# A change to a kernel

A Trainium2 kernel in raw Bass. Each change is traced through the code before it is run; then its result is given, and at the end why.

## The inputs

From the reference program:

~~~python
kernel_name = 'mk_gnn_preln_d1_gnn_r8_5211be'
_drawn_inputs = setup_inputs
def setup_inputs(seed: int=0):
    np.random.seed(seed)
    _w = jnp.asarray
    def _rec_inputs():
        import jax
        import jax.numpy as jnp
        _gk = jax.random.key(seed)
        x = -0.000202 + 1 * jax.random.normal(jax.random.fold_in(_gk, 1), (12500, 64), jnp.float32)
        src = jax.random.randint(jax.random.fold_in(_gk, 2), (400000,), 0, 12500, jnp.int32)
        dst = jax.random.randint(jax.random.fold_in(_gk, 3), (400000,), 0, 12500, jnp.int32)
        _o = jnp.argsort(dst, stable=True)
        src = src[_o]
        dst = dst[_o]
        edge_weight1 = 9.9816e-05 + 0.999782 * jax.random.normal(jax.random.fold_in(_gk, 12), (400000, 1), jnp.float32)
        return (x, src, dst, edge_weight1)
    x, src, dst, edge_weight1 = _rec_inputs()
    def _L0_gnn_setup():
        import jax, jax.numpy as jnp
        import numpy as np
        N = 12500
        E = 156250
        H = 64
        T = 2
        def _gru_cell(inp, h, Wih, bih, Whh, bhh):
            gi = inp @ Wih.T + bih
            gh = h @ Whh.T + bhh
            i_r, i_z, i_n = jnp.split(gi, 3, axis=1)
            h_r, h_z, h_n = jnp.split(gh, 3, axis=1)
            r = jax.nn.sigmoid(i_r + h_r)
            z = jax.nn.sigmoid(i_z + h_z)
            n = jnp.tanh(i_n + r * h_n)
            return (1.0 - z) * n + z * h
        key = jax.random.key(seed)
        ks = jax.random.split(key, 10)
        s = 0.1
        return {'x': jax.random.normal(ks[0], (N, H), dtype=jnp.float32), 'edge_index': jax.random.randint(ks[1], (2, E), 0, N, dtype=jnp.int64), 'edge_attr': jax.random.normal(ks[2], (E, 1), dtype=jnp.float32), 'msg_W': jax.random.normal(ks[3], (T, H, 2 * H + 1), dtype=jnp.float32) * s, 'msg_b': jax.random.normal(ks[4], (T, H), dtype=jnp.float32) * s, 'gru_Wih': jax.random.normal(ks[5], (T, 3 * H, H), dtype=jnp.float32) * s, 'gru_bih': jax.random.normal(ks[6], (T, 3 * H), dtype=jnp.float32) * s, 'gru_Whh': jax.random.normal(ks[7], (T, 3 * H, H), dtype=jnp.float32) * s, 'gru_bhh': jax.random.normal(ks[8], (T, 3 * H), dtype=jnp.float32) * s}
    _L0_gnn_all = _L0_gnn_setup()
    _L0_gnn_in = {k: v for k, v in _L0_gnn_all.items() if k in ('msg_W', 'msg_b', 'gru_Wih', 'gru_bih', 'gru_Whh', 'gru_bhh')}
    del _L0_gnn_all
    return {'x': x, 'src': src, 'dst': dst, 'edge_weight1': edge_weight1, 'L0_gnn_msg_W': _L0_gnn_in['msg_W'], 'L0_gnn_msg_b': _L0_gnn_in['msg_b'], 'L0_gnn_gru_Wih': _L0_gnn_in['gru_Wih'], 'L0_gnn_gru_bih': _L0_gnn_in['gru_bih'], 'L0_gnn_gru_Whh': _L0_gnn_in['gru_Whh'], 'L0_gnn_gru_bhh': _L0_gnn_in['gru_bhh']}
def setup_inputs(seed=0):
    import zlib
    import numpy as np
    out = dict(_drawn_inputs(seed))
    spreads = {}
    factors = {}
    for name, (base, spread) in spreads.items():
        noise = np.random.default_rng([zlib.crc32(name.encode()), seed]).standard_normal(out[name].shape)
        drawn = base * np.exp(spread * noise) if base else spread * noise
        out[name] = jnp.asarray(drawn.astype(out[name].dtype))
    for name, factor in factors.items():
        out[name] = (out[name] * factor).astype(out[name].dtype)
    return out
~~~

## The kernel

This version passes the check below. Parts that the changes do not touch are left out, as marked.

~~~python
from contextlib import ExitStack
import concourse.bass as bass
from concourse import mybir
P = 128
F32 = mybir.dt.float32
F16 = mybir.dt.float16
BF16 = mybir.dt.bfloat16
I32 = mybir.dt.int32
I16 = mybir.dt.int16
U8 = mybir.dt.uint8
ALU = mybir.AluOpType
ACT = mybir.ActivationFunctionType
AX = mybir.AxisListType
EPS = 1e-5
SLOTS = 64
# ... lines 16 to 24 left out
        self.engine, self.sem, self.at = engine, sem, 0
# ... lines 26 to 29 left out
def wait(engine, sem, value):
    if not isinstance(value, int) or value > 0:
        engine.wait_ge(sem, value)
# ... lines 33 to 43 left out
def tiles_per_chunk(tiles, nodes, node_tiles):
    edges = tiles * P
    fits = [k for k in range(1, tiles + 1)
            if tiles % k == 0 and k * P * nodes <= 0.8 * P * edges and k * P <= 0.52 * SLOTS * node_tiles]
# ... lines 48 to 50 left out
def along(t, n):
    return t.rearrange("p (a o) -> p a o", o=1).broadcast_to([t.shape[0], t.shape[1], n])
def across(t, n):
    return t.rearrange("p (o b) -> p o b", o=1).broadcast_to([t.shape[0], n, t.shape[1]])
def build(nc, x, src, dst, attr, msg_W, msg_b, Wih, bih, Whh, bhh, out):
    N, H = x.shape
# ... lines 57 to 61 left out
    ET = E // P
    CT = tiles_per_chunk(ET, N, NT)
    C = ET // CT
    TP = -(-CT // 2)
    RP = min(4, CT // 2)
    R0, R1 = CT // 2 * 2 - 2 * RP, CT // 2 * 2
    NG = -(-RP // 2)
    PIECES = [(p0, p1) for p0, p1 in ((-(-TP * k // 4), -(-TP * (k + 1) // 4)) for k in range(4)) if p1 > p0]
# ... lines 70 to 84 left out
    with ExitStack() as ctx:
# ... lines 86 to 89 left out
        def sb(name, shape, dt=F32, scope=ctx):
            return scope.enter_context(nc.sbuf_tensor(fresh(name), shape, dt))
        def ps(name, shape, dt=F32, scope=ctx):
            return scope.enter_context(nc.psum_tensor(fresh(name), shape, dt))
        def sem(name):
            return ctx.enter_context(nc.semaphore(name))
# ... lines 96 to 108 left out
        parts_dram = [dram(f"parts_dram{b}", [NP, 2 * H], F16) for b in range(2)]
        lanes_dram = dram("lanes_dram", [NT, NQ * QC * SLOTS], F16)
        h = sb("h", [P, NT, HA])
        ident = sb("ident", [P, P])
        earlier = sb("earlier", [P, P])
# ... lines 114 to 119 left out
        ones = sb("ones", [P, P])
        zeros = sb("zeros", [P, HA])
        wmsg = sb("wmsg", [H, ROUNDS, 2 * H + 2])
        wmsg_parts = sb("wmsg_parts", [H, ROUNDS, 2 * H])
        pick = sb("pick", [HA, 2])
        w_sum = sb("w_sum", [P, ROUNDS, G])
        w_node = sb("w_node", [HA, ROUNDS, 4 * H + G])
        iota = sb("iota", [P, P], F16)
        degree = sb("degree", [P, NT])
        at_slot = sb("at_slot", [P, NT, JP], I16)
        src_lane = at_slot[:].bitcast(F16)
        attr_slot = sb("attr_slot", [P, NT, JP])
        rows_now = sb("rows_now", [P, C, 2 * H], F16)
        first = sb("first", [1, C], I32)
        spans = sb("spans", [1, C], I32)
        misfit = sb("misfit", [1, 1], I32)
        padded = sem("padded")
        edges_in = sem("edges_in")
        const = sem("const")
        rows_in = sem("rows_in")
        inputs = sem("inputs")
        cleared = sem("cleared")
        var_ready = sem("var_ready")
        std_ready = sem("std_ready")
        turned = sem("turned")
        gate_w = sem("gate_w")
        biases = sem("biases")
        folded = sem("folded")
        fold_used = sem("fold_used")
        parts_ready = sem("parts_ready")
        dve_own = sem("dve_own")
        high_ready = sem("high_ready")
        rest_ready = sem("rest_ready")
        low_ready = sem("low_ready")
        parts_out = sem("parts_out")
        N_CONST, N_INPUTS, N_BIASES = 9, 16 * (2 + 2 * ROUNDS), 16 * 3 * ROUNDS
        loop_scope = ctx.enter_context(ExitStack())
        attr_e = sb("attr_e", [P, C, 2 * TP], scope=loop_scope)
# ... lines 158 to 164 stand in the diff
        dst_i = sb("dst_i", [P, C, CT], I32, scope=edge_scope)
        prep_scope = ctx.enter_context(ExitStack())
        wih = sb("wih", [H, 3, ROUNDS, H], scope=prep_scope)
        whh = sb("whh", [H, 3, ROUNDS, H], scope=prep_scope)
        wihT = sb("wihT", [H, ROUNDS, G], scope=prep_scope)
        bias = sb("bias", [HA, ROUNDS, 4 * H], scope=prep_scope)
        wide = sb("wide", [P, NT, H], scope=prep_scope)
        total, mean, var, std, newton, rstd = [sb(n, [P, NT], scope=prep_scope)
                                               for n in ("total", "mean", "var", "std", "newton", "rstd")]
        iota_i = sb("iota_i", [P, P], I32, scope=prep_scope)
        ps_a = ps("ps_a", [P, 512], scope=prep_scope)
        ps_b = ps("ps_b", [P, 512], scope=prep_scope)
        with nc.Block() as block:
            @block.sync
            def _(sp):
                with nc.allow_non_contiguous_dma(reason="small weights"):
                    sp.wait_ge(padded, 1)
                    sp.dma_start(h[:, 0:NT - 1, 0:H],
                                 x[0:(NT - 1) * P, :].rearrange("(t p) f -> p t f", p=P)).then_inc(rows_in, 16)
                    sp.dma_start(h[0:TAIL, NT - 1, 0:H], x[(NT - 1) * P:N, :]).then_inc(rows_in, 16)
                    sp.dma_start(dst_i[:], dst.rearrange("(c p t) -> p c t", p=P, t=CT)).then_inc(edges_in, 16)
                    sp.dma_start(src_i[:], src.rearrange("(c p t) -> p c t", p=P, t=CT)).then_inc(edges_in, 16)
                    sp.dma_start(attr_e[:, :, 0:CT], attr.rearrange("(c p t) o -> p c (t o)", p=P, t=CT)).then_inc(edges_in, 16)
                    sp.wait_ge(edges_in, 48)
            @block.gpsimd
            def _(pool):
                nc.gpsimd.memset(h[:, NT - 1, 0:H], 0.0).then_inc(padded, 1)
                nc.gpsimd.iota(lane_no_i[:], pattern=[[0, 1]], base=0, channel_multiplier=1).then_inc(const, 1)
                nc.gpsimd.iota(iota_i[:], pattern=[[1, P]], base=0, channel_multiplier=0).then_inc(const, 1)
                nc.gpsimd.memset(zeros[:], 0.0).then_inc(const, 1)
                nc.gpsimd.memset(ones[:], 1.0).then_inc(const, 1)
                pool.wait_ge(const, 4)
                nc.gpsimd.affine_select(out=ident[:], in_=ones[:], compare_op=ALU.is_equal, fill=0.0, base=0,
                                        pattern=[[-1, P]], channel_multiplier=1).then_inc(const, 1)
                nc.gpsimd.affine_select(out=earlier[:], in_=ones[:], compare_op=ALU.is_gt, fill=0.0, base=0,
                                        pattern=[[-1, P]], channel_multiplier=1).then_inc(const, 1)
                nc.gpsimd.affine_select(out=later[:], in_=ones[:], compare_op=ALU.is_gt, fill=0.0, base=0,
                                        pattern=[[1, P]], channel_multiplier=-1).then_inc(const, 1)
# ... lines 203 to 248 left out
            def _(dve):
                step = Chain(dve, dve_own)
                rows = h[:, :, 0:H]
                def per_row(t):
                    return t[:].rearrange("p (t o) -> p t o", o=1).broadcast_to([P, NT, H])
# ... lines 254 to 261 left out
                step(nc.vector.tensor_reduce(total[:], rows, AX.X, ALU.add))
                step(nc.vector.tensor_scalar(mean[:], total[:], 1.0 / H, None, ALU.mult))
                step(nc.vector.tensor_tensor(rows, rows, per_row(mean), ALU.subtract))
                step(nc.vector.tensor_tensor(wide[:], rows, rows, ALU.mult))
                step(nc.vector.tensor_reduce(total[:], wide[:], AX.X, ALU.add))
                nc.vector.tensor_scalar(var[:], total[:], 1.0 / H, EPS, ALU.mult, ALU.add).then_inc(var_ready, 1)
                dve.wait_ge(std_ready, 1)
                step(nc.vector.reciprocal(newton[:], std[:]))
                step(nc.vector.tensor_tensor(newton[:], newton[:], var[:], ALU.mult))
                step(nc.vector.tensor_tensor(newton[:], newton[:], std[:], ALU.add))
                step(nc.vector.tensor_scalar(newton[:], newton[:], 0.5, None, ALU.mult))
                step(nc.vector.reciprocal(rstd[:], newton[:]))
                step(nc.vector.tensor_tensor(rows, rows, per_row(rstd), ALU.mult))
# ... lines 275 to 277 left out
                nc.vector.tensor_scalar(wmsg_parts[:, :, H:2 * H], wmsg[:, :, 0:H], 1.0 / LO, None,
                                        ALU.mult).then_inc(parts_ready, 1)
                dve.wait_ge(gate_w, 3 * ROUNDS)
                dve.wait_ge(biases, N_BIASES)
                for r in range(ROUNDS):
                    step(nc.vector.tensor_tensor(w_node[:, r, 0:4 * H], w_node[:, r, 0:4 * H], bias[:, r, :], ALU.add))
                    dve.wait_ge(folded, r + 1)
                    nc.vector.tensor_copy(w_sum[:, r, :], ps_a[:, 0:G]).then_inc(fold_used, 1)
                    nc.vector.scalar_tensor_tensor(out=w_node[:, r, 0:G], in0=ps_b[0:HA, 0:G], scalar=pick[:, 0:1],
                                                   in1=w_node[:, r, 0:G], op0=ALU.mult, op1=ALU.add).then_inc(fold_used, 1)
                    nc.vector.tensor_scalar(w_node[:, r, 4 * H:4 * H + G], ps_b[0:HA, 0:G], pick[:, 1:2], None,
                                            ALU.mult).then_inc(fold_used, 1)
        prep_scope.close()
        part_i = sb("part_i", [P, C, CT], I32, scope=edge_scope)
        lane_f = sb("lane_f", [P, C, CT], scope=edge_scope)
        CE = C + C % 2
        tile_T = sb("tile_T", [P, CT, CE], F16, scope=edge_scope)
        twins_T = (lane_f[:].rearrange("p c t -> p (c t)").bitcast(F16)[:, 0:CT * CE]
                   .rearrange("p (t c) -> p t c", t=CT))
        alike = sb("alike", [P, CT, CE], F16, scope=edge_scope)
# ... lines 298 to 306 left out
        with nc.Block() as block:
# ... lines 308 to 321 left out
                sp.wait_ge(parts_out, 16)
            @block.tensor
            def _(te):
                te.wait_ge(firstf_ready, 1)
                nc.tensor.matmul(ps_first[:, 0:C], ones[0:1, :], firstf[:], start=True, stop=True).then_inc(first_ps, 1)
            @block.vector
            def _(dve):
                step = Chain(dve, dve_edges)
                dve.wait_ge(edges_in, 48)
                step(nc.vector.tensor_copy(firstf[:], dst_i[0:1, :, 0]))
                step(nc.vector.tensor_scalar(firstf[:], firstf[:], float(NP - P), 0.0, ALU.min, ALU.max))
                nc.vector.tensor_copy(first[:], firstf[:]).then_inc(firstf_ready, 1)
                dve.wait_ge(firstf_ready, 1)
                step(nc.vector.tensor_scalar(lastf[:], firstf[:], float(2 * P - 1), None, ALU.add))
                step(nc.vector.tensor_copy(spans[:], lastf[:]))
                step(nc.vector.tensor_scalar(spans[:], spans[:], 7, None, ALU.arith_shift_right))
                dve.wait_ge(first_ps, 1)
                step(nc.vector.tensor_copy(first_all[:], ps_first[:, 0:C]))
                step(nc.vector.tensor_copy(lane_f[:], dst_i[:]))
                step(nc.vector.tensor_tensor(lane_f[:], lane_f[:], along(first_all[:], CT), ALU.subtract))
                step(nc.vector.tensor_reduce(stray[:, 0:1], lane_f[:], AX.XY, ALU.max))
                step(nc.vector.tensor_reduce(stray[:, 1:2], lane_f[:], AX.XY, ALU.min))
                step(nc.vector.tensor_scalar(part_i[:], src_i[:], P - 1, None, ALU.bitwise_and))
                if CT % 2:
                    step(nc.vector.memset(code[:, :, CT:], 0.0))
                    step(nc.vector.memset(attr_e[:, :, CT:], 0.0))
                    step(nc.vector.memset(tile_e[:, :, CT:], -1.0))
                step(nc.vector.tensor_scalar(lane_f[:], lane_f[:], 1.0, None, ALU.add))
                step(nc.vector.tensor_copy(code[:, :, 0:CT], part_i[:]))
                step(nc.vector.scalar_tensor_tensor(out=code[:, :, 0:CT], in0=code[:, :, 0:CT], scalar=float(P),
                                                    in1=lane_f[:], op0=ALU.mult, op1=ALU.add))
                step(nc.vector.tensor_scalar(part_i[:], src_i[:], 7, None, ALU.arith_shift_right))
                if C % 2:
                    step(nc.vector.memset(tile_T[:, :, C:], 0.0))
                step(nc.vector.tensor_copy(tile_T[:, :, 0:C], part_i[:].rearrange("p c t -> p t c")))
                step(nc.vector.tensor_copy(tile_e[:, :, 0:CT], part_i[:]))
                step(nc.vector.memset(twins_T, 0.0))
                for d in range(1, CT):
# ... lines 360 to 366 stand in the diff
        edge_scope.close()
        iota_tiles = sb("iota_tiles", [P, NT, 2], F16, scope=loop_scope)
        iota_slots = sb("iota_slots", [P, SLOTS, 2], F16, scope=loop_scope)
        below_big = sb("below_big", [P, 1], scope=loop_scope)
        lift = sb("lift", [P, P], F16, scope=loop_scope)
        unit16 = sb("unit16", [P, P], F16, scope=loop_scope)
        before16 = sb("before16", [P, P], F16, scope=loop_scope)
        pair = range(2)
        onehot = [sb(f"onehot{b}", [P, TP, NT, 2], F16, scope=loop_scope) for b in pair]
        slot1 = [sb(f"slot1{b}", [P, TP, SLOTS, 2], F16, scope=loop_scope) for b in pair]
# ... lines 377 to 383 stand in the diff
        ps_count_bank = [ps(f"ps_count{b}", [P, 512], scope=loop_scope) for b in pair]
        ps_slots_bank = [ps(f"ps_slots{b}", [P, 512], scope=loop_scope) for b in pair]
        ps_check = ps("ps_check", [P, 512], scope=loop_scope)
        ps_before = [t[:, 0:NT] for t in ps_before_bank]
        ps_count = [t[:, 0:4 * NT].rearrange("p (t s) -> p t s", t=4) for t in ps_count_bank]
        ps_slots = [t[:, 0:NT] for t in ps_slots_bank]
        mats = sem("mats")
        onehot_ready = sem("onehot_ready")
        onehot32_ready = sem("onehot32_ready")
        before_ps = sem("before_ps")
        before_ready = sem("before_ready")
        count_ps = sem("count_ps")
        top_ready = sem("top_ready")
        top_act = sem("top_act")
        rank_ready = sem("rank_ready")
        slot_ready = sem("slot_ready")
        made = sem("made")
        last_codes = sem("last_codes")
# ... lines 402 to 408 stand in the diff
            return (placed_vals[b][:, 2 * p0:2 * p1, v, :].rearrange("p (g k) s -> p g k s", k=2),
                    slot1[b][:, p0:p1, :, :].rearrange("p g s k -> p g k s"),
                    values[:, bass.ds(c, 1), 2 * p0:2 * p1].rearrange("p (o s) (g k) -> p (o g) k s", s=1, k=2)
                    .broadcast_to([P, p1 - p0, 2, SLOTS]))
        def more_after(c):
            return not (isinstance(c, int) and c == C - 1)
        def group(g):
            return range(R0 // 2 + 2 * g, min(R0 // 2 + 2 * g + 2, R1 // 2))
        with nc.Block() as block:
            @block.sync
            def _(sp):
                with sp.Fori(0, C) as c:
                    at = sp.value_load(first[0:1, bass.ds(c, 1)], min_val=0, max_val=NP - P)
                    sp.dma_start(rows_now[:, bass.ds(c, 1), :].rearrange("p o f -> p (o f)"),
                                 parts_dram[0][bass.ds(at, P), :]).then_inc(windows_in, 16)
                sp.wait_ge(windows_in, 16 * C)
            @block.tensor
            def _(te):
                te.wait_ge(mats, 4)
                def place(c, b):
                    te.wait_ge(onehot32_ready, c + 1)
                    wait(te, slots_kept, 2 * (c - 1))
                    for n, (p0, p1) in enumerate(PIECES):
                        if n < len(PIECES) - 1:
                            te.wait_ge(placed_ready, BY_POOL * c + 2 * n + 2)
                        else:
                            te.wait_ge(placed_ready, BY_POOL * (c + 1))
                            te.wait_ge(last_codes, c + 1)
                        for t in range(2 * p0, min(2 * p1, CT)):
                            last = nc.tensor.matmul(ps_slots[b][:], placed_vals[b][:, t, :, :].rearrange("p v s -> p (v s)"),
                                                    onehot32[b][:, t // 2, t % 2, :], start=(t == 0), stop=(t == CT - 1))
                    last.then_inc(slots_ps, 1)
# ... lines 441 to 446 stand in the diff
                    last.then_inc(before_ps, 1)
                count_lanes(0, 0)
                def body(c, b, half):
                    te.wait_ge(before_ready, c + 1)
                    for g in range(NG):
                        wait(te, top_act, c * NG + g - 1)
                        n = len(group(g)) * 2
                        out = ps_count[(b * NG + g) % 2][:, 0:n, :]
                        nc.tensor.matmul(out, unit16[:], across(lanes_before[b][:], n), start=True, stop=False)
                        nc.tensor.matmul(out, lift[:], onehot[b][:, group(g)[0]:group(g)[-1] + 1, :, :]
                                         .rearrange("p g s k -> p g k s"), start=False, stop=True).then_inc(count_ps, 1)
                    if more_after(c):
                        count_lanes(c + 1, 1 - b)
                    if past(c, 1):
                        place(c - 1, 1 - b)
                in_pairs(te, C - 1, body)
                body(C - 1, (C - 1) % 2, (C - 1) // 2)
                place(C - 1, (C - 1) % 2)
            @block.scalar
            def _(act):
                def keep(c, b, half):
                    act.wait_ge(slots_ps, c + 1)
                    lanes = slice(b * SLOTS, b * SLOTS + SLOTS)
                    plain(nc.scalar.activation(at_slot[lanes, :, bass.ds(half, 1)].rearrange("p s o -> p (s o)"),
                                               ps_slots[b][0:SLOTS, :], ACT.Copy)).then_inc(slots_kept, 1)
                    plain(nc.scalar.activation(attr_slot[lanes, :, bass.ds(half, 1)].rearrange("p s o -> p (s o)"),
                                               ps_slots[b][SLOTS:2 * SLOTS, :], ACT.Copy)).then_inc(slots_kept, 1)
                act.wait_ge(mats, 4)
# ... lines 475 to 481 stand in the diff
                    wait(act, rank_ready, c - 1)
                    for g in range(NG):
                        act.wait_ge(count_ps, c * NG + g + 1)
                        wait(act, top_act, c * NG)
                        for k in range(2 * len(group(g))):
                            t = 2 * group(g)[0] + k
                            last = nc.scalar.activation(ps_count[(b * NG + g) % 2][:, k, :], ps_count[(b * NG + g) % 2][:, k, :], ACT.Relu,
                                                        bias=below_big[:, 0:1], accum_out=top[b][:, t:t + 1])
                        last.then_inc(top_act, 1)
                    if more_after(c):
                        take_before(c + 1, 1 - b)
                    wait(act, slots_ps, c - 1)
                    nc.scalar.activation(onehot32[b][:], onehot[b][:].rearrange("p g s k -> p g k s"),
                                         ACT.Copy).then_inc(onehot32_ready, 1)
                    if past(c, 1):
                        keep(c - 1, 1 - b, half - 1 + b)
                in_pairs(act, C - 1, body)
                body(C - 1, (C - 1) % 2, (C - 1) // 2)
                keep(C - 1, (C - 1) % 2, (C - 1) // 2)
            @block.gpsimd
            def _(pool):
                def body(c, b, half):
                    pool.wait_ge(slot_ready, c + 1)
                    wait(pool, slots_ps, c - 1)
                    for p0, p1 in PIECES:
                        if p1 < TP:
                            plain(nc.gpsimd.tensor_tensor(*product(c, b, p0, p1, 0), ALU.mult)).then_inc(placed_ready, 1)
                        plain(nc.gpsimd.tensor_tensor(*product(c, b, p0, p1, 1), ALU.mult)).then_inc(placed_ready, 1)
                in_pairs(pool, C, body)
            @block.vector
            def _(dve):
                nc.vector.tensor_scalar(lift[:], ident[:], BIG, None, ALU.mult).then_inc(mats, 1)
# ... lines 514 to 524 stand in the diff
                    wait(dve, onehot32_ready, c - 1)
                    nc.vector.tensor_tensor(onehot[b][:],
                                            iota_tiles[:].rearrange("p (o s) k -> p o s k", o=1).broadcast_to([P, TP, NT, 2]),
                                            tile_e[:, bass.ds(c, 1), :].rearrange("p (o s) (g k) -> p (o g) s k", s=1, k=2)
# ... lines 529 to 557 stand in the diff
                        hot(c + 1, 1 - b)
                    ranks(c, b)
# ... lines 560 to 566 stand in the diff
        over = sb("over", [3, 4], scope=loop_scope)
        dve_check = sem("dve_check")
        over_ready = sem("over_ready")
        over_ps = sem("over_ps")
        with nc.Block() as block:
            @block.tensor
            def _(te):
                te.wait_ge(check_ready, 1)
                nc.tensor.transpose(ps_check[0:3, 0:P], check[:], ident[:]).then_inc(check_ps, 1)
                te.wait_ge(over_ready, 1)
                nc.tensor.matmul(ps_check[0:1, P:P + 1], over[:, 3:4], ones[0:3, 0:1], start=True, stop=True).then_inc(over_ps, 1)
# ... lines 578 to 584 stand in the diff
                dve.wait_ge(check_ps, 1)
                step(nc.vector.tensor_reduce(over[:, 2:3], ps_check[0:3, 0:P], AX.X, ALU.max))
                nc.vector.tensor_scalar(over[:, 3:4], over[:, 2:3], 0.0, None, ALU.is_gt).then_inc(over_ready, 1)
                dve.wait_ge(over_ps, 1)
                step(nc.vector.tensor_scalar(misfit[:], ps_check[0:1, P:P + 1], 1.0, None, ALU.min))
        loop_scope.close()
        windows_scope = ctx.enter_context(ExitStack())
        rows_next = sb("rows_next", [P, C, 2 * H], F16, scope=windows_scope)
        rows_of = (rows_now, rows_next)
        slot_scope = windows_scope.enter_context(ExitStack())
        dst_i16 = sb("dst_i16", [P, NT, JP], I16, scope=slot_scope)
        src_i16 = sb("src_i16", [P, NT, JP], I16, scope=slot_scope)
        dst_lane = sb("dst_lane", [P, J, NT], scope=slot_scope)
        lanes_T = [sb(f"lanes_T{b}", [NT, UJ * P], F16, scope=slot_scope) for b in pair]
        ps_lanes = [ps(f"ps_lanes{b}", [P, UJ * P], scope=slot_scope) for b in pair]
        unpacked = sem("unpacked")
        lanes_ps = sem("lanes_ps")
        lanes_ready = sem("lanes_ready")
        lanes_out = [sem(f"lanes_out{b}") for b in pair]
        dve_unpack = sem("dve_unpack")
        with nc.Block() as block:
            @block.vector
            def _(dve):
                step = Chain(dve, dve_unpack)
                step(nc.vector.tensor_scalar(at_slot[:], at_slot[:], -1.0, None, ALU.add))
                step(nc.vector.tensor_scalar(dst_i16[:].bitcast(I32), at_slot[:].bitcast(I32), (P - 1) * 0x10001, None,
                                             ALU.bitwise_and))
                nc.vector.tensor_copy(dst_lane[:], dst_i16[:, :, 0:J].rearrange("p s j -> p j s")).then_inc(unpacked, 1)
                step(nc.vector.tensor_scalar(src_i16[:].bitcast(I32), at_slot[:].bitcast(I32), 7, 0x1ff * 0x10001,
                                             ALU.arith_shift_right, ALU.bitwise_and))
                step(nc.vector.tensor_copy(src_lane, src_i16[:]))
            @block.tensor
            def _(te):
                te.wait_ge(unpacked, 1)
                for u in range(NU):
                    wait(te, lanes_ready, u - 1)
                    for k, j in enumerate(pairs_of(u)):
                        last = nc.tensor.transpose(ps_lanes[u % 2][0:NT, k * P:(k + 1) * P], dst_lane[:, j, :], ident[:])
                    last.then_inc(lanes_ps, 1)
# ... lines 624 to 631 left out
            def _(sp):
# ... lines 633 to 636 left out
                for b in pair:
# ... lines 638 to 647 left out
        def sums_round(r, scope):
            hcur, sumT, hT, gi, rz, tn, cand = gru_buffers(scope)
            lanes = [sb(f"lanes{q}", [P, QC * SLOTS], F16, scope=scope) for q in range(NQ)]
            dst1 = [sb(f"dst1{q}", [P, QC * SLOTS], F16, scope=scope) for q in range(NQ)]
            src1 = [sb(f"src1{q}", [P, UQ, P, UJ], F16, scope=scope) for q in range(NQ)]
            rows = [sb(f"rows{b}", [P, UJ, 2 * H], F16, scope=scope) for b in range(4)]
            x_rows = attr_slot[:].rearrange("p s j -> p (s j)")[:, 0:NT * H].rearrange("p (t f) -> p t f", t=NT)
            out_rows = [sb(f"out_rows{b}", [P, H], scope=scope) for b in range(2)]
            new_parts = [sb(f"new_parts{b}", [P, 2 * H], F16, scope=scope) for b in range(2)]
# ... lines 657 to 660 left out
            iota_units = sb("iota_units", [P, P, UJ], F16, scope=scope)
            nothing = sb("nothing", [P, P], F16, scope=scope)
# ... lines 663 to 682 left out
            def fetch_lanes(engine, s):
                for q in range(NQ):
                    wait(engine, dst1_ready, (s - 1) * NQ + q + 1)
                    n = min((q + 1) * QC, 2 * J) - q * QC
                    plain(engine.dma_start(lanes[q][:, 0:n * SLOTS],
                                           lanes_dram[bass.ds(s, 1), q * QC * SLOTS:(q * QC + n) * SLOTS]
                                           .broadcast_to([P, n * SLOTS]))).then_inc(lanes_in[q], 16)
            def done_with(s, q):
                return (s - 1) * NU + units_of(q)[-1] + 1
            with nc.Block() as block:
                @only(block.sync, TENSOR_PATH)
                def _(sp):
# ... lines 695 to 704 left out
                    with sp.Fori(0, C) as c:
                        at = sp.value_load(first[0:1, bass.ds(c, 1)], min_val=0, max_val=NP - P)
                        span = sp.value_load(spans[0:1, bass.ds(c, 1)], min_val=1, max_val=NT)
                        sp.wait_ge(new_stored, 16 * span)
                        sp.dma_start(rows_of[(r + 1) % 2][:, bass.ds(c, 1), :].rearrange("p o f -> p (o f)"),
                                     parts_dram[(r + 1) % 2][bass.ds(at, P), :]).then_inc(next_in, 16)
                    sp.wait_ge(next_in, 16 * C)
                @only(block.gpsimd, TENSOR_PATH)
                def _(pool):
                    def put_out(k, b, half, n=P):
                        pool.wait_ge(h_new, k + 1)
                        wait(pool, out_stored, 16 * k)
                        plain(nc.gpsimd.tensor_tensor(out_rows[b][0:n, :], x_rows[0:n, bass.ds(k, 1), :].rearrange("p o f -> p (o f)"),
                                                      h[0:n, bass.ds(k, 1), 0:H].rearrange("p o f -> p (o f)"),
                                                      ALU.add)).then_inc(out_ready, 1)
                        pool.wait_ge(out_ready, k + 1)
                        plain(pool.dma_start(out[bass.ds(k * P, n), :], out_rows[b][0:n, :])).then_inc(out_stored, 16)
# ... lines 722 to 727 left out
                    def split_attr(s, b):
# ... lines 729 to 731 left out
                        plain(nc.gpsimd.tensor_copy(attr_left[b][:], attr_slot[:, bass.ds(s, 1), 0:J]
# ... lines 733 to 744 left out
                    def store_rows(k, b):
                        pool.wait_ge(h_new, k + 1)
                        wait(pool, new_stored, 16 * k)
                        now = h[:, bass.ds(k, 1), 0:H].rearrange("p o f -> p (o f)")
# ... lines 749 to 753 left out
                        plain(nc.gpsimd.tensor_scalar(new_parts[b][:, H:2 * H], new_rest[:], LO, None, ALU.mult)).then_inc(new_low, 1)
                        pool.wait_ge(new_low, k + 1)
                        plain(pool.dma_start(parts_dram[(r + 1) % 2][bass.ds(k * P, P), :], new_parts[b][:])).then_inc(new_stored, 16)
# ... lines 757 to 769 left out
                def _(te):
                    def gather(s, u):
# ... lines 772 to 775 left out
                        for k, j in enumerate(pairs_of(u)):
                            for half in range(2):
                                c = 2 * j + half
                                if c < C:
                                    last = nc.tensor.matmul(
                                        ps_rows[u % 4][half * SLOTS:(half + 1) * SLOTS, k * 2 * H:(k + 1) * 2 * H],
                                        dst1[q][:, (c - q * QC) * SLOTS:(c - q * QC + 1) * SLOTS], rows_of[r % 2][:, c, :],
# ... lines 783 to 834 left out
                def _(act):
                    def take(s, u):
# ... lines 837 to 840 left out
                        if u == NU - 1 and C % 2:
                            if n > 1:
                                nc.scalar.activation(rows[u % 4][:, 0:n - 1, :], cut(ps_rows[u % 4][:])[:, 0:n - 1, :], ACT.Copy)
                            nc.scalar.activation(rows[u % 4][0:SLOTS, n - 1, :], cut(ps_rows[u % 4][:])[0:SLOTS, n - 1, :],
# ... lines 845 to 885 left out
                def _(dve):
                    def one_hots(s, q):
# ... lines 888 to 890 left out
                        nc.vector.tensor_scalar(dst1[q][:, 0:n * SLOTS], lanes[q][:, 0:n * SLOTS], lane_no[:, 0:1], None,
# ... lines 892 to 894 left out
                        nc.vector.tensor_tensor(src1[q][:, 0:len(units)],
                                                iota_units[:].rearrange("p (o l) k -> p o l k", o=1)
                                                .broadcast_to([P, len(units), P, UJ]),
                                                src_lane[:, bass.ds(s, 1), units[0] * UJ:(units[-1] + 1) * UJ]
                                                .rearrange("p (o l) (u k) -> p (o u) l k", l=1, k=UJ)
                                                .broadcast_to([P, len(units), P, UJ]),
                                                ALU.is_equal).then_inc(src1_ready, 1)
                    def current(k, b):
                        if r == 0:
                            dve.wait_ge(sums4_ready, k + 1)
                            plain(nc.vector.tensor_reduce(h[:, bass.ds(k, 1), H:H + 1],
                                                          sums4[b][:, 0:3].rearrange("p (o f) -> p o f", o=1),
                                                          AX.X, ALU.add)).then_inc(attr_sum, 1)
                            plain(nc.vector.tensor_copy(degree[:, bass.ds(k, 1)], sums4[b][:, 3:4])).then_inc(attr_sum, 1)
                            dve.wait_ge(attr_sum, 2 * k + 2)
                        wait(dve, turned, k - 1)
                        plain(nc.vector.tensor_copy(hcur[b][:].rearrange("p (o f) -> p o f", o=1),
                                                    h[:, bass.ds(k, 1), :])).then_inc(cur_ready, 1)
                    def gate_inputs(k, b):
# ... lines 914 to 916 left out
                        nc.vector.scalar_tensor_tensor(out=gi[b][:], in0=ps_gates[:, 4 * H:4 * H + G],
                                                       scalar=degree[:, bass.ds(k, 1)], in1=gi[b][:],
                                                       op0=ALU.mult, op1=ALU.add).then_inc(gi_ready, 1)
                    def tanh_inputs(k, b):
                        dve.wait_ge(rz_ready, k + 1)
                        nc.vector.tensor_tensor(tn[b][:], rz[b][:, 0:H], ps_gates[:, G:4 * H], ALU.mult).then_inc(tn_half, 1)
                        dve.wait_ge(tn_half, k + 1)
                        nc.vector.tensor_tensor(tn[b][:], tn[b][:], gi[b][:, 2 * H:G], ALU.add).then_inc(tn_ready, 1)
                    def mix(k, b):
# ... lines 926 to 928 left out
                        nc.vector.tensor_tensor(tn[b][:], tn[b][:], rz[b][:, H:2 * H], ALU.mult).then_inc(mixed, 1)
                        dve.wait_ge(mixed, 2 * k + 2)
                        nc.vector.tensor_tensor(h[:, bass.ds(k, 1), 0:H], tn[b][:].rearrange("p (o f) -> p o f", o=1),
                                                cand[b][:].rearrange("p (o f) -> p o f", o=1), ALU.add).then_inc(h_new, 1)
# ... lines 933 to 960 left out
        def general_round(r, scope):
# ... lines 962 to 969 left out
            before = sb("before", [P, HA], scope=scope)
            after = sb("after", [P, HA], scope=scope)
# ... lines 972 to 993 left out
            with nc.Block() as block:
                @only(block.sync, GENERAL_PATH)
                def _(sp):
                    with nc.allow_non_contiguous_dma(reason="rows of nodes"):
# ... lines 998 to 1001 left out
                        sp.dma_start(sums_dram.rearrange("(t p) f -> p t f", p=P),
                                     zeros[:].rearrange("p (o f) -> p o f", o=1).broadcast_to([P, NT, HA])).then_inc(stored, 16)
                    sp.wait_ge(stored, 32)
                @only(block.gpsimd, GENERAL_PATH)
                def _(pool):
                    pool.wait_ge(stored, 32)
                    last_node = pool.to_reg(N - 1)
                    def body(i):
                        pool.wait_ge(now_ready, 3 * i + 3)
                        nc.gpsimd.indirect_dma_start(
                            out=payload[:, 0:H], out_offset=None, in_=h_dram,
                            in_offset=bass.IndirectOffsetOnAxis(ap=dst_now[:], axis=0)).wait_op(stored, 32, 'sem-ge').then_inc(h_got, 16)
                        wait(pool, put_done, 16 * i)
                        nc.gpsimd.indirect_dma_start(
                            out=before[:], out_offset=None, in_=sums_dram,
                            in_offset=bass.IndirectOffsetOnAxis(ap=src_now[:], axis=0)).wait_op(stored, 32, 'sem-ge').then_inc(before_got, 16)
                        pool.wait_ge(put_ready, i + 1)
                        pool.wait_ge(after_ready, i + 1)
                        nc.gpsimd.indirect_dma_start(
                            out=sums_dram, out_offset=bass.IndirectOffsetOnAxis(ap=put_at[:], axis=0),
# ... lines 1022 to 1027 left out
                def _(te):
                    def body(i):
                        te.wait_ge(now_ready, 3 * i + 3)
                        nc.tensor.transpose(ps_a[:, 0:P], srcf[:].broadcast_to([P, P]), ident[:]).then_inc(srcT_ready, 1)
# ... lines 1032 to 1038 left out
                def _(dve):
                    dve.wait_ge(edges_in, 48)
                    nc.vector.memset(payload[:, HA - 1:HA], 1.0)
                    def body(i):
                        wait(dve, put_done, 16 * i)
                        nc.vector.tensor_copy(dst_now[:], dst_sb[:, bass.ds(i, 1)]).then_inc(now_ready, 1)
                        nc.vector.tensor_copy(src_now[:], src_sb[:, bass.ds(i, 1)])
                        nc.vector.tensor_copy(payload[:, H:H + 1], attr_sb[:, bass.ds(i, 1)]).then_inc(now_ready, 1)
                        nc.vector.tensor_copy(srcf[:], src_sb[:, bass.ds(i, 1)]).then_inc(now_ready, 1)
# ... lines 1048 to 1051 left out
                        nc.vector.tensor_tensor(dup[:], same[:], earlier[:], ALU.mult).then_inc(dve_edge, 1)
                        dve.wait_ge(dve_edge, N_OWN * i + 2)
                        nc.vector.tensor_reduce(ndup[:], dup[:], AX.X, ALU.add).then_inc(dve_edge, 1)
                        dve.wait_ge(dve_edge, N_OWN * i + 3)
                        nc.vector.tensor_scalar(ndup[:], ndup[:], 1.0, SKIP, ALU.min, ALU.mult).then_inc(dve_edge, 1)
                        dve.wait_ge(dve_edge, N_OWN * i + 4)
                        nc.vector.tensor_tensor(putf[:], ndup[:], srcf[:], ALU.add).then_inc(dve_edge, 1)
# ... lines 1059 to 1062 left out
                        nc.vector.tensor_tensor(after[:], before[:], ps_b[:, 0:HA], ALU.add).then_inc(after_ready, 1)
# ... lines 1064 to 1078 left out
            with nc.Block() as block:
                @only(block.sync, GENERAL_PATH)
                def _(sp):
                    def body(k, b, half):
                        wait(sp, h_new, 2 * half)
                        sp.dma_start(sums[b][:], sums_dram[bass.ds(k * P, P), :]).then_inc(sums_got[b], 16)
# ... lines 1085 to 1111 left out
                def _(dve):
                    def body(k, b, half):
                        own = lambda n: 5 * k + n
                        dve.wait_ge(sums_got[b], 16 * half + 16)
                        nc.vector.tensor_copy(h[:, bass.ds(k, 1), H:H + 1],
                                              sums[b][:, H:H + 1].rearrange("p (o f) -> p o f", o=1)).then_inc(dve_gru, 1)
                        dve.wait_ge(dve_gru, own(1))
                        nc.vector.tensor_copy(hcur[b][:].rearrange("p (o f) -> p o f", o=1),
                                              h[:, bass.ds(k, 1), :]).then_inc(cur_ready, 1)
# ... lines 1121 to 1123 left out
                        nc.vector.scalar_tensor_tensor(out=gi[b][:], in0=ps_gates[b][:, 4 * H:4 * H + G],
                                                       scalar=sums[b][:, H + 1:HA], in1=gi[b][:],
                                                       op0=ALU.mult, op1=ALU.add).then_inc(gi_ready, 1)
                        dve.wait_ge(gi_ready, k + 1)
                        dve.wait_ge(rz_ready, k + 1)
                        nc.vector.tensor_tensor(tn[b][:], rz[b][:, 0:H], ps_gates[b][:, G:4 * H], ALU.mult).then_inc(dve_gru, 1)
                        dve.wait_ge(dve_gru, own(3))
                        nc.vector.tensor_tensor(tn[b][:], tn[b][:], gi[b][:, 2 * H:G], ALU.add).then_inc(tn_ready, 1)
# ... lines 1132 to 1135 left out
                        nc.vector.tensor_tensor(tn[b][:], tn[b][:], rz[b][:, H:2 * H], ALU.mult).then_inc(dve_gru, 1)
                        dve.wait_ge(dve_gru, own(5))
                        nc.vector.tensor_tensor(h[:, bass.ds(k, 1), 0:H], tn[b][:].rearrange("p (o f) -> p o f", o=1),
                                                cand[b][:].rearrange("p (o f) -> p o f", o=1), ALU.add).then_inc(h_new, 1)
# ... lines 1140 to 1151 left out
        with nc.Block() as block:
# ... lines 1153 to 1162 left out
            def _(dve):
                dve.wait_ge(x_again, 32)
                nc.vector.tensor_tensor(wide[:, 0:NT - 1, :], wide[:, 0:NT - 1, :], h[:, 0:NT - 1, 0:H], ALU.add).then_inc(added, 1)
                nc.vector.tensor_tensor(wide[0:TAIL, NT - 1, :], wide[0:TAIL, NT - 1, :], h[0:TAIL, NT - 1, 0:H],
                                        ALU.add).then_inc(added, 1)
# ... lines 1168 to 1184 left out
~~~

## The check

Each version is built for the chip and then run in the instruction-level simulator with its race detector on. The run must end, and the outputs must be finite and agree with the reference within bounds. A version can fail by a data race, a semaphore race, a deadlock, NaN or inf, wrong values, a read of memory that it has not written, or a refusal by the build. The simulator fills memory that was never written with NaN and refuses most reads of bytes that still belong to an earlier tile.

## Change 1, to the kernel above

~~~diff
--- before.py
+++ after.py
@@ -158,7 +158,6 @@
         code = sb("code", [P, C, 2 * TP], scope=loop_scope)
         tile_e = sb("tile_e", [P, C, 2 * TP], F16, scope=loop_scope)
         twins = sb("twins", [P, C, CT], U8, scope=loop_scope)
-        worst = sb("worst", [P, CT], scope=loop_scope)
         stray = sb("stray", [P, 2], scope=loop_scope)
         edge_scope = ctx.enter_context(ExitStack())
         src_i = sb("src_i", [P, C, CT], I32, scope=edge_scope)
@@ -360,7 +359,6 @@
                     step(nc.vector.tensor_tensor(alike[:, d:, :], tile_T[:, d:, :], tile_T[:, 0:CT - d, :], ALU.is_equal))
                     step(nc.vector.tensor_tensor(twins_T[:, d:, :], twins_T[:, d:, :], alike[:, d:, :], ALU.add))
                 step(nc.vector.tensor_copy(twins[:], twins_T[:, :, 0:C].rearrange("p t c -> p c t")))
-                step(nc.vector.memset(worst[:], 0.0))
                 step(nc.vector.memset(at_slot[:], 0))
                 dve.wait_ge(low_ready, 1)
                 step(nc.vector.memset(attr_slot[:], 0.0))
@@ -377,7 +375,7 @@
         onehot32 = [sb(f"onehot32{b}", [P, TP, 2, NT], scope=loop_scope) for b in pair]
         lanes_before = [sb(f"lanes_before{b}", [P, NT], F16, scope=loop_scope) for b in pair]
         top = [sb(f"top{b}", [P, CT], scope=loop_scope) for b in pair]
-        rank = [sb(f"rank{b}", [P, 2 * TP], F16, scope=loop_scope) for b in pair]
+        rank_all = tile_e
         placed_vals = [sb(f"placed_vals{b}", [P, 2 * TP, 2, SLOTS], scope=loop_scope) for b in pair]
         unused = sb("unused", [P, CT - (R1 - R0), NT], BF16, scope=loop_scope)
         ps_before_bank = [ps(f"ps_before{b}", [P, 512], scope=loop_scope) for b in pair]
@@ -402,7 +400,6 @@
         placed_ready = sem("placed_ready")
         slots_ps = sem("slots_ps")
         slots_kept = sem("slots_kept")
-        worst_ready = sem("worst_ready")
         windows_in = sem("windows_in")
         def product(c, b, p0, p1, v):
             values = (code, attr_e)[v]
@@ -441,6 +438,7 @@
                 def count_lanes(c, b):
                     te.wait_ge(onehot_ready, c + 1)
                     wait(te, before_ready, c - 1)
+                    wait(te, top_ready, c - 1)
                     for t in range(CT):
                         last = nc.tensor.matmul(ps_before[b], before16[:], onehot[b][:, t // 2, :, t % 2],
                                                 start=(t == 0), stop=(t == CT - 1))
@@ -475,7 +473,6 @@
                 def take_before(c, b):
                     act.wait_ge(before_ps, c + 1)
                     wait(act, count_ps, (c - 1) * NG)
-                    wait(act, top_ready, c - 1)
                     nc.scalar.activation(lanes_before[b][:], ps_before[b], ACT.Copy).then_inc(before_ready, 1)
                 take_before(0, 0)
                 def body(c, b, half):
@@ -514,11 +511,9 @@
                 nc.vector.tensor_copy(unit16[:], ident[:]).then_inc(mats, 1)
                 nc.vector.tensor_copy(before16[:], later[:]).then_inc(mats, 1)
                 nc.vector.memset(below_big[:], -BIG).then_inc(mats, 1)
-                nc.vector.memset(rank[0][:], -1.0).then_inc(made, 1)
-                nc.vector.memset(rank[1][:], -1.0).then_inc(made, 1)
                 nc.vector.tensor_copy(iota_slots[:], along(iota[:, 0:SLOTS], 2)).then_inc(made, 1)
                 nc.vector.tensor_copy(iota_tiles[:], along(iota[:, 0:NT], 2)).then_inc(made, 1)
-                dve.wait_ge(made, 4)
+                dve.wait_ge(made, 2)
                 def hot(c, b):
                     wait(dve, count_ps, (c - 1) * NG)
                     wait(dve, top_ready, c - 1)
@@ -529,29 +524,28 @@
                                             .broadcast_to([P, TP, NT, 2]), ALU.is_equal).then_inc(onehot_ready, 1)
                 def ranks(c, b):
                     dve.wait_ge(onehot_ready, c + 1)
-                    dve.wait_ge(before_ready, c + 1)
+                    dve.wait_ge(before_ps, c + 1)
                     for k, t in enumerate(t for t in range(CT) if not R0 <= t < R1):
                         last = nc.vector.scalar_tensor_tensor(out=unused[:, k, :], in0=onehot[b][:, t // 2, :, t % 2],
-                                                              scalar=1.0, in1=lanes_before[b][:], op0=ALU.mult,
+                                                              scalar=1.0, in1=ps_before[b], op0=ALU.mult,
                                                               op1=ALU.mult, accum_out=top[b][:, t:t + 1])
                     last.then_inc(top_ready, 1)
                 def slots(c, b):
                     dve.wait_ge(top_ready, c + 1)
                     dve.wait_ge(top_act, (c + 1) * NG)
                     wait(dve, slot_ready, c - 1)
-                    nc.vector.tensor_tensor(rank[b][:, 0:CT], top[b][:], twins[:, bass.ds(c, 1), :].rearrange("p o t -> p (o t)"),
-                                            ALU.add).then_inc(rank_ready, 1)
+                    nc.vector.tensor_tensor(rank_all[:, bass.ds(c, 1), 0:CT], top[b][:].rearrange("p (o t) -> p o t", o=1),
+                                            twins[:, bass.ds(c, 1), :], ALU.add).then_inc(rank_ready, 1)
                     dve.wait_ge(rank_ready, c + 1)
                     wait(dve, placed_ready, BY_POOL * (c - 1))
                     nc.vector.tensor_tensor(slot1[b][:],
                                             iota_slots[:].rearrange("p (o s) k -> p o s k", o=1).broadcast_to([P, TP, SLOTS, 2]),
-                                            rank[b][:].rearrange("p (g s k) -> p g s k", s=1, k=2).broadcast_to([P, TP, SLOTS, 2]),
+                                            rank_all[:, bass.ds(c, 1), :].rearrange("p (o s) (g k) -> p (o g) s k", s=1, k=2)
+                                            .broadcast_to([P, TP, SLOTS, 2]),
                                             ALU.is_equal).then_inc(slot_ready, 1)
                     dve.wait_ge(slot_ready, c + 1)
                     wait(dve, slots_ps, c - 1)
                     nc.vector.tensor_tensor(*product(c, b, *PIECES[-1], 0), ALU.mult).then_inc(last_codes, 1)
-                    wait(dve, worst_ready, c)
-                    nc.vector.tensor_tensor(worst[:], worst[:], rank[b][:, 0:CT], ALU.max).then_inc(worst_ready, 1)
                 hot(0, 0)
                 def body(c, b, half):
                     if more_after(c):
@@ -560,7 +554,7 @@
                     slots(c, b)
                 in_pairs(dve, C - 1, body)
                 body(C - 1, (C - 1) % 2, (C - 1) // 2)
-                dve.wait_ge(worst_ready, C)
+                dve.wait_ge(rank_ready, C)
         check_ready = sem("check_ready")
         check_ps = sem("check_ps")
         check = sb("check", [P, 3], scope=loop_scope)
@@ -578,7 +572,7 @@
             @block.vector
             def _(dve):
                 step = Chain(dve, dve_check)
-                step(nc.vector.tensor_reduce(check[:, 0:1], worst[:], AX.X, ALU.max))
+                step(nc.vector.tensor_reduce(check[:, 0:1], rank_all[:], AX.XY, ALU.max))
                 step(nc.vector.tensor_scalar(check[:, 0:1], check[:, 0:1], float(SLOTS - 1), None, ALU.subtract))
                 step(nc.vector.tensor_scalar(check[:, 1:2], stray[:, 0:1], float(P - 1), None, ALU.subtract))
                 nc.vector.tensor_scalar(check[:, 2:3], stray[:, 1:2], -1.0, None, ALU.mult).then_inc(check_ready, 1)
~~~

### Trace

1. The hunks, in order.
   - The `worst` buffer and its memset go.
   - `rank` (two F16 buffers) becomes `rank_all = tile_e`.
   - Semaphore `worst_ready` goes.
   - `count_lanes` gains `wait(te, top_ready, c - 1)`.
   - `take_before` loses the same wait.
   - Two rank memsets go, and the `made` wait falls from 4 to 2.
   - `ranks` waits on `before_ps` instead of `before_ready`, and reads `ps_before[b]` instead of `lanes_before[b]`.
   - `slots` writes and reads `rank_all[:, c, :]`; the `worst` update goes.
   - The closing wait becomes `rank_ready, C`.
   - The check reduces `rank_all[:]` over XY.

2. Sizes. N=12500, H=64 and E=400000, so ET=3125. NT is 98 (98·128=12544). The divisors of 3125 that fit are limited by k≤25.6 and k≤25.48, so CT=25. Then C=125, TP=13, RP=4, R0=16, R1=24 and NG=2. PIECES are (0,4), (4,7), (7,10), (10,13). Buffers only shrink.

3. Is the padding of the aliased buffer right? The old `rank` held -1.0 in column 25. `tile_e` is [P,125,26], and since CT is odd, `step(nc.vector.memset(tile_e[:, :, CT:], -1.0))` fills column 25 in the earlier block. `slots` writes only `0:CT`. The pad therefore still matches no slot, and each element read has a writer under that memory.

4. Does the rank write destroy tile numbers still needed? `hot(c)` is the printed reader of `tile_e[:, c, :]`. On trip 0 the order is `hot(0)`, `hot(1)`, `ranks(0)`, `slots(0)`. `ranks(0)` has `dve.wait_ge(onehot_ready, c + 1)`, so `hot(0)` has finished before row 0 is overwritten. On trip 60, `hot(61)` reads row 61 while `slots(60)` writes row 60. On trip 124 no `hot` follows, and `hot(124)` was waited for through `onehot_ready` 125. The Pool products read `code`, `attr_e` and `slot1`, not ranks. The alias is safe.

5. Rank producer and consumer. The add writes [P,1,25] from `top[b]` viewed as [P,1,25] and twins [P,1,25]. `dve.wait_ge(rank_ready, c + 1)` precedes the comparison. The view `p (o s) (g k) -> p (o g) s k` gives [P,13,1,2], broadcast to [P,13,64,2], the same form that `hot` uses. F16 holds small integers exactly. There is no reuse between chunks, so no extra wait is needed.

6. The maximum. `worst` began at 0 and accumulated each rank maximum. The new reduction covers 125·26 values including -1 pads, and a rank-fit test against 63 cannot be tripped by -1. The last rank writes are covered by `dve.wait_ge(rank_ready, C)`: 125 increments, one per `slots`. F16 in and F32 out with max accumulates nothing at low precision. All reads of `rank_all` precede `loop_scope.close()`.

7. `made`. The two remaining increments are `iota_slots` and `iota_tiles`, and the wait is for 2. The printed PE and ACT streams use `mats` 4, which still has its four increments: lift, unit16, before16 and below_big.

8. The new PSUM operand. `scalar_tensor_tensor` takes F16 SBUF `in0` and fp32 PSUM `in1`. The Trainium skill, on PSUM, allows one PSUM tensor input to a VectorE instruction. `accum_out` stays in the F32 `top`. Counts are at most a few dozen, so reading fp32 instead of the F16 copy gives the same integers.

9. Who may overwrite `ps_before[b]` while `ranks` reads it? `count_lanes(c)` reuses chunk c-2's bank. It now waits `before_ready` c-1 (ACT has copied c-2) and `top_ready` c-1 (`ranks(c-2)` is done, since its last accumulation increments once). For c=2 both are 1; for c=124 both are 123. Write after read is closed on both readers.

10. Does ACT need its removed wait? `lanes_before[b]` is now read only by the PE count matmuls. `wait(act, count_ps, (c - 1) * NG)` at c=2 needs 2, meaning both groups of chunk 0 are finished. The removed wait protected only the old DVE read.

11. Does the new PE wait close a cycle? In PE body c, `count_lanes(c+1)` waits `top_ready` c, that is `ranks(c-1)`. It needs `before_ps` c, raised in PE body c-2, and follows `hot(c)`, which needs `count_ps` (c-1)·2, also from body c-2. Before it, `slots(c-2)` needs `top_act` from chunk c-2 and `slots_ps` c-3, whose last place ran in PE body c-3. Everything needed is earlier than the wait. At c=1, `ranks(0)` needs only `hot(0)`, `hot(1)` and the initial `count_lanes(0,0)`. No cycle.

12. `top` and `onehot`. ACT still has `wait(act, rank_ready, c - 1)` before rewriting `top[b]`. `ranks(c)` follows the `rank_ready` c-1 wait made in `slots(c-2)`. `hot(c)` keeps its `top_ready`, `count_ps` and `onehot32_ready` waits, so `onehot[b]` is covered.

13. Do ACT and DVE now read one bank together? `take_before(c)` and `ranks(c)` both start from `before_ps` c+1. In a middle trip, say c=60, `hot(61)` first waits `onehot32_ready` 60. ACT issues `take_before(60)` ahead of that `onehot32` in body 59, and the skill calls ScalarE's queue strict FIFO, so the copy starts earlier. At c=0 the wait value is 0 and nothing separates the two reads. At c=124 there is no `hot(125)`, so again no printed wait separates them.

14. What this overlap can do. Both accesses are reads, so no order of the two changes a byte, and neither reads unwritten memory: 25 matmuls finished first. The skill's PSUM page warns that read against read on one bank and quadrant also raises a collision on the chip. At c=0 the overlap in time is plausible: `hot(1)` covers 2548 F16 elements while the PE runs 25 matmuls of 98 columns, so both engines may be idle when `before_ps` rises. This is a real hardware hazard. As a memory race it has no writer, and whether the check counts a pair of reads as a bank conflict is not settled by the code.

15. Weighing. Alias, padding, counts, overwrite order and progress all close. The riskiest new access is the DVE read of `ps_before[b]`. Its write hazard is closed by `wait(te, top_ready, c - 1)`, and only the read-read overlap with ACT on the first and last chunks remains. It alters no value in an ordinary data-flow sense, so a pass is somewhat likelier. A reported bank conflict is the one serious alternative.

Verdict before the run: it passes the check (chance of passing: 60 in 100).

### Result

The version failed with a data race.

~~~text
PsumBankConflict: PSUM bank conflict (core 0): Activation READ(ps_before0) and the earlier DVE READ(ps_before0) both use PSUM bank 0, partitions 0-31, and nothing orders them: the earlier instruction is DVE instruction #123 and engine Activation is only synchronized with DVE instructions through #110.
Prior Instruction I-1277 : DVE TensorScalarPtr out=[dt.bfloat16@unused_set+1078:[[1666, 128], [1, 98]], dt.float32@top0_set+11:[[25, 128], [1, 1]]] in=[dt.float16@onehot0_set+981:[[2548, 128], [2, 98]], 1, dt.float32@ps_before0_set:[[512, 128], [1, 98]]] op0=AluOpType.mult reverse0=False op1=AluOpType.mult reverse1=False apply_transpose=False is_tensor_scalar_addr=False is_scalar_tensor_tensor=True is_tensor_tensor_scan=False negate_second_output=False 
Current Instruction I-932 : ACT Activation wait:S[before_ps]>=1 out=[dt.float16@lanes_before0_set:[[98, 128], [1, 98]]] in=[dt.float32@ps_before0_set:[[512, 128], [1, 98]], 0, 1, 0] func=ActivationFunctionType.Copy  update:S[before_ready]++1
~~~

## Trying a fix

Step 13 found this pair at c=0. ACT's `S[before_ps]>=1` is `take_before(0)`; DVE instruction #123 is a `ranks(0)` read of `ps_before0`, bank 0, partitions 0-31. ACT is synchronized with DVE only through #110. The changed `before_ps` wait in `ranks` needs ACT's completion instead.

~~~diff
--- before.py
+++ after.py
@@ -525,5 +525,5 @@
                 def ranks(c, b):
                     dve.wait_ge(onehot_ready, c + 1)
-                    dve.wait_ge(before_ps, c + 1)
+                    dve.wait_ge(before_ready, c + 1)
                     for k, t in enumerate(t for t in range(CT) if not R0 <= t < R1):
                         last = nc.vector.scalar_tensor_tensor(out=unused[:, k, :], in0=onehot[b][:, t // 2, :, t % 2],
~~~

`before_ready` c+1 follows ACT's copy of chunk c, so DVE reads the bank afterwards, and the matmuls are ordered through ACT. ACT's read of chunk c+2 follows PE's `before_ps`, whose `top_ready` c+1 wait covers `ranks(c)`. Progress still closes: `take_before(c)` needs only chunk c-1's count groups, not `ranks(c)`. No space or count changes. The remaining risk is a fault hidden behind this one, perhaps in the aliased `tile_e`. Chance of passing: 90 in 100.

The patched version passed the check.

The run confirms that this order clears the reported conflict; the patched version was not run on a chip. The patch cures the fault. It gives up letting DVE's reads start beside ACT's copy, but DVE still reads `ps_before[b]` directly. The "only" in the forecast's "needs only chunk c-1's count groups" is false: beside `wait(act, count_ps, (c - 1) * NG)`, which by itself needs the count groups through chunk c-2, `take_before(c)` also has `act.wait_ge(before_ps, c + 1)`, behind which stands the PE's `top_ready` wait for `ranks(c-2)`. Neither wait depends on `ranks(c)`, so progress still closes.

## Why change 1 failed

The deciding rule is in the Trainium skill's PSUM page: two engines' reads of one bank and quadrant also conflict when they overlap in time, though neither changes a byte. Before the change DVE read the SBUF copy `lanes_before[b]` after waiting on `before_ready`, so only ACT read the bank.

The skill says that overlapping reads raise `PSUM_COLLISION` and mostly return wrong data, so on a chip the kernel's result would be at risk whenever they overlap (not run).

The trace in hindsight. Steps 14 and 15 discounted what step 13 had found: "no order of the two changes a byte" and "not settled by the code". The first is true of order but does not answer overlap: by the PSUM page that step 14 itself cites, colliding readers mostly get wrong data, so step 15's "alters no value" is no ground for a pass. The second is true of the code and of the check's printed text, but the skill's rule made a reported conflict the likelier outcome, and the result shows that the check counts it as a data race.

Steps 9 and 13, on the write order and on the unordered pair, hold. For c=124, step 13's same unordered pair is also closed in the patched version by the `before_ready` wait.

To carry over. When an operand moves from an SBUF copy to the PSUM bank that another engine is still copying out, check for an order between the two readers, on the first and last trips too; reads by two engines on one bank and quadrant are a conflict when nothing orders them, and reads that are ordered or lie in different banks or quadrants are not.
